# GNN kernel: resident x for the first node phase, fewer padded edge steps, and reordered work in the node phases

A Trainium2 kernel in raw Bass, reviewed for correctness before it was run.

## The reference

~~~python
import numpy as np
import jax
import jax.numpy as jnp
def _softmax(x, axis=-1):
    return jax.nn.softmax(x, axis=axis)
def _gelu(x):
    return jax.nn.gelu(x, approximate=True)
def _silu(x):
    return jax.nn.silu(x)
def _sigmoid(x):
    return jax.nn.sigmoid(x)
def _layernorm(x, axis=-1, eps=1e-05):
    m = jnp.mean(x, axis=axis, keepdims=True)
    v = jnp.var(x, axis=axis, keepdims=True)
    return (x - m) / jnp.sqrt(v + eps)
def _scatter_add(tgt, idx, src, axis=0):
    return tgt.at[idx].add(src)
def _segment_sum(src, seg, n):
    return jax.ops.segment_sum(src, seg, n)
kernel_name = 'mk_gnn_resnorm_d2_gnn_r8_034087'
def setup_inputs(seed: int=0):
    np.random.seed(seed)
    _w = jnp.asarray
    def _rec_inputs():
        import jax
        import jax.numpy as jnp
        _gk = jax.random.key(seed)
        x = -0.0003713 + 1 * jax.random.normal(jax.random.fold_in(_gk, 1), (6250, 256), jnp.float32)
        src = jax.random.randint(jax.random.fold_in(_gk, 2), (200000,), 0, 6250, jnp.int32)
        dst = jax.random.randint(jax.random.fold_in(_gk, 3), (200000,), 0, 6250, jnp.int32)
        _o = jnp.argsort(dst, stable=True)
        src = src[_o]
        dst = dst[_o]
        edge_attr_16 = 0.000254156 + 0.999948 * jax.random.normal(jax.random.fold_in(_gk, 11), (200000, 16), jnp.float32)
        return (x, src, dst, edge_attr_16)
    x, src, dst, edge_attr_16 = _rec_inputs()
    def _L0_gnn_setup():
        import jax, jax.numpy as jnp
        import numpy as np
        N = 6250
        E = 100000
        F = 256
        H = 8
        C1 = 32
        C2 = 32
        ED = 16
        NEG_SLOPE = 0.2
        def gat_conv(x, src, dst, edge_attr, W, att_src, att_dst, W_e, att_e, bias, n_nodes):
            Hh, C = att_src.shape
            xp = (x @ W).reshape(-1, Hh, C)
            a_src = jnp.einsum('nhc,hc->nh', xp, att_src)
            a_dst = jnp.einsum('nhc,hc->nh', xp, att_dst)
            w_e = jnp.einsum('dhc,hc->dh', W_e.reshape(-1, Hh, C), att_e)
            a_edge = edge_attr @ w_e
            alpha = a_src[src] + a_dst[dst] + a_edge
            alpha = jax.nn.leaky_relu(alpha, NEG_SLOPE)
            m = jax.lax.stop_gradient(jax.ops.segment_max(alpha, dst, num_segments=n_nodes))
            ex = jnp.exp(alpha - m[dst])
            denom = jax.ops.segment_sum(ex, dst, num_segments=n_nodes)
            alpha = ex / (denom[dst] + 1e-16)
            msg = xp[src] * alpha[:, :, None]
            out = jax.ops.segment_sum(msg, dst, num_segments=n_nodes)
            return out.reshape(n_nodes, Hh * C) + bias
        key = jax.random.key(seed)
        ks = jax.random.split(key, 16)
        s = 0.05
        f32 = jnp.float32
        return {'x': jax.random.normal(ks[0], (N, F), f32), 'edge_index': jax.random.randint(ks[1], (2, E), 0, N, dtype=jnp.int32), 'edge_attr': jax.random.normal(ks[2], (E, ED), f32), 'W1': jax.random.normal(ks[3], (F, H * C1), f32) * s, 'att_src1': jax.random.normal(ks[4], (H, C1), f32) * s, 'att_dst1': jax.random.normal(ks[5], (H, C1), f32) * s, 'W_e1': jax.random.normal(ks[6], (ED, H * C1), f32) * s, 'att_e1': jax.random.normal(ks[7], (H, C1), f32) * s, 'b1': jnp.zeros((H * C1,), f32), 'W2': jax.random.normal(ks[8], (H * C1, H * C2), f32) * s, 'att_src2': jax.random.normal(ks[9], (H, C2), f32) * s, 'att_dst2': jax.random.normal(ks[10], (H, C2), f32) * s, 'W_e2': jax.random.normal(ks[11], (ED, H * C2), f32) * s, 'att_e2': jax.random.normal(ks[12], (H, C2), f32) * s, 'b2': jnp.zeros((H * C2,), f32)}
    _L0_gnn_all = _L0_gnn_setup()
    _L0_gnn_in = {k: v for k, v in _L0_gnn_all.items() if k in ('W1', 'att_src1', 'att_dst1', 'W_e1', 'att_e1', 'b1', 'W2', 'att_src2', 'att_dst2', 'W_e2', 'att_e2', 'b2')}
    del _L0_gnn_all
    def _L1_gnn_setup():
        import jax, jax.numpy as jnp
        import numpy as np
        N_NODES = 3125
        N_EDGES = 50000
        D_IN = 256
        D_OUT = 256
        HEADS = 8
        HEAD_DIM = D_OUT // HEADS
        NEG_SLOPE = 0.2
        LN_EPS = 1e-05
        def layer_norm(x, g, b):
            mu = jnp.mean(x, axis=-1, keepdims=True)
            var = jnp.mean((x - mu) ** 2, axis=-1, keepdims=True)
            return (x - mu) * jax.lax.rsqrt(var + LN_EPS) * g + b
        def gelu_tanh(x):
            c = np.sqrt(2.0 / np.pi).astype(np.float32)
            return 0.5 * x * (1.0 + jnp.tanh(c * (x + 0.044715 * x ** 3)))
        key = jax.random.key(seed)
        ks = jax.random.split(key, 16)
        s_in = 1.0 / np.sqrt(D_IN)
        s_out = 1.0 / np.sqrt(D_OUT)
        s_ff = 1.0 / np.sqrt(4 * D_OUT)
        return {'x': jax.random.normal(ks[0], (N_NODES, D_IN), jnp.float32), 'edge_index': jax.random.randint(ks[1], (2, N_EDGES), 0, N_NODES, jnp.int64), 'W': jax.random.normal(ks[2], (D_IN, HEADS * HEAD_DIM), jnp.float32) * s_in, 'att_src': jax.random.normal(ks[3], (HEADS, HEAD_DIM), jnp.float32) * s_out, 'att_dst': jax.random.normal(ks[4], (HEADS, HEAD_DIM), jnp.float32) * s_out, 'bias': jnp.zeros((D_OUT,), jnp.float32), 'W_res': jax.random.normal(ks[5], (D_IN, D_OUT), jnp.float32) * s_in, 'ln1_g': jnp.ones((D_IN,), jnp.float32), 'ln1_b': jnp.zeros((D_IN,), jnp.float32), 'ln2_g': jnp.ones((D_OUT,), jnp.float32), 'ln2_b': jnp.zeros((D_OUT,), jnp.float32), 'ffn_w1': jax.random.normal(ks[6], (D_OUT, 4 * D_OUT), jnp.float32) * s_out, 'ffn_b1': jnp.zeros((4 * D_OUT,), jnp.float32), 'ffn_w2': jax.random.normal(ks[7], (4 * D_OUT, D_OUT), jnp.float32) * s_ff, 'ffn_b2': jnp.zeros((D_OUT,), jnp.float32)}
    _L1_gnn_all = _L1_gnn_setup()
    _L1_gnn_in = {k: v for k, v in _L1_gnn_all.items() if k in ('W', 'att_src', 'att_dst', 'bias', 'W_res', 'ln1_g', 'ln1_b', 'ln2_g', 'ln2_b', 'ffn_w1', 'ffn_b1', 'ffn_w2', 'ffn_b2')}
    del _L1_gnn_all
    return {'x': x, 'src': src, 'dst': dst, 'edge_attr_16': edge_attr_16, 'L0_gnn_W1': _L0_gnn_in['W1'], 'L0_gnn_att_src1': _L0_gnn_in['att_src1'], 'L0_gnn_att_dst1': _L0_gnn_in['att_dst1'], 'L0_gnn_W_e1': _L0_gnn_in['W_e1'], 'L0_gnn_att_e1': _L0_gnn_in['att_e1'], 'L0_gnn_b1': _L0_gnn_in['b1'], 'L0_gnn_W2': _L0_gnn_in['W2'], 'L0_gnn_att_src2': _L0_gnn_in['att_src2'], 'L0_gnn_att_dst2': _L0_gnn_in['att_dst2'], 'L0_gnn_W_e2': _L0_gnn_in['W_e2'], 'L0_gnn_att_e2': _L0_gnn_in['att_e2'], 'L0_gnn_b2': _L0_gnn_in['b2'], 'L1_gnn_W': _L1_gnn_in['W'], 'L1_gnn_att_src': _L1_gnn_in['att_src'], 'L1_gnn_att_dst': _L1_gnn_in['att_dst'], 'L1_gnn_bias': _L1_gnn_in['bias'], 'L1_gnn_W_res': _L1_gnn_in['W_res'], 'L1_gnn_ln1_g': _L1_gnn_in['ln1_g'], 'L1_gnn_ln1_b': _L1_gnn_in['ln1_b'], 'L1_gnn_ln2_g': _L1_gnn_in['ln2_g'], 'L1_gnn_ln2_b': _L1_gnn_in['ln2_b'], 'L1_gnn_ffn_w1': _L1_gnn_in['ffn_w1'], 'L1_gnn_ffn_b1': _L1_gnn_in['ffn_b1'], 'L1_gnn_ffn_w2': _L1_gnn_in['ffn_w2'], 'L1_gnn_ffn_b2': _L1_gnn_in['ffn_b2']}
def reference(x, src, dst, edge_attr_16, L0_gnn_W1, L0_gnn_att_src1, L0_gnn_att_dst1, L0_gnn_W_e1, L0_gnn_att_e1, L0_gnn_b1, L0_gnn_W2, L0_gnn_att_src2, L0_gnn_att_dst2, L0_gnn_W_e2, L0_gnn_att_e2, L0_gnn_b2, L1_gnn_W, L1_gnn_att_src, L1_gnn_att_dst, L1_gnn_bias, L1_gnn_W_res, L1_gnn_ln1_g, L1_gnn_ln1_b, L1_gnn_ln2_g, L1_gnn_ln2_b, L1_gnn_ffn_w1, L1_gnn_ffn_b1, L1_gnn_ffn_w2, L1_gnn_ffn_b2):
    import jax
    import jax.numpy as jnp
    def _L0_gnn_ref(x, edge_index, edge_attr, W1, att_src1, att_dst1, W_e1, att_e1, b1, W2, att_src2, att_dst2, W_e2, att_e2, b2):
        import jax, jax.numpy as jnp
        import numpy as np
        N = 6250
        E = 100000
        F = 256
        H = 8
        C1 = 32
        C2 = 32
        ED = 16
        NEG_SLOPE = 0.2
        def gat_conv(x, src, dst, edge_attr, W, att_src, att_dst, W_e, att_e, bias, n_nodes):
            Hh, C = att_src.shape
            xp = (x @ W).reshape(-1, Hh, C)
            a_src = jnp.einsum('nhc,hc->nh', xp, att_src)
            a_dst = jnp.einsum('nhc,hc->nh', xp, att_dst)
            w_e = jnp.einsum('dhc,hc->dh', W_e.reshape(-1, Hh, C), att_e)
            a_edge = edge_attr @ w_e
            alpha = a_src[src] + a_dst[dst] + a_edge
            alpha = jax.nn.leaky_relu(alpha, NEG_SLOPE)
            m = jax.lax.stop_gradient(jax.ops.segment_max(alpha, dst, num_segments=n_nodes))
            ex = jnp.exp(alpha - m[dst])
            denom = jax.ops.segment_sum(ex, dst, num_segments=n_nodes)
            alpha = ex / (denom[dst] + 1e-16)
            msg = xp[src] * alpha[:, :, None]
            out = jax.ops.segment_sum(msg, dst, num_segments=n_nodes)
            return out.reshape(n_nodes, Hh * C) + bias
        src, dst = (edge_index[0], edge_index[1])
        h = jax.nn.relu(x)
        h = gat_conv(h, src, dst, edge_attr, W1, att_src1, att_dst1, W_e1, att_e1, b1, N)
        h = jax.nn.relu(h)
        h = gat_conv(h, src, dst, edge_attr, W2, att_src2, att_dst2, W_e2, att_e2, b2, N)
        return h + x
    def _L1_gnn_ref(x, edge_index, W, att_src, att_dst, bias, W_res, ln1_g, ln1_b, ln2_g, ln2_b, ffn_w1, ffn_b1, ffn_w2, ffn_b2):
        import jax, jax.numpy as jnp
        import numpy as np
        N_NODES = 3125
        N_EDGES = 50000
        D_IN = 256
        D_OUT = 256
        HEADS = 8
        HEAD_DIM = D_OUT // HEADS
        NEG_SLOPE = 0.2
        LN_EPS = 1e-05
        def layer_norm(x, g, b):
            mu = jnp.mean(x, axis=-1, keepdims=True)
            var = jnp.mean((x - mu) ** 2, axis=-1, keepdims=True)
            return (x - mu) * jax.lax.rsqrt(var + LN_EPS) * g + b
        def gelu_tanh(x):
            c = np.sqrt(2.0 / np.pi).astype(np.float32)
            return 0.5 * x * (1.0 + jnp.tanh(c * (x + 0.044715 * x ** 3)))
        N = x.shape[0]
        xn = layer_norm(x, ln1_g, ln1_b)
        loops = jnp.arange(N, dtype=edge_index.dtype)
        src = jnp.concatenate([edge_index[0], loops])
        dst = jnp.concatenate([edge_index[1], loops])
        h = (xn @ W).reshape(N, HEADS, HEAD_DIM)
        a_src = jnp.einsum('nhd,hd->nh', h, att_src)
        a_dst = jnp.einsum('nhd,hd->nh', h, att_dst)
        e = jax.nn.leaky_relu(a_src[src] + a_dst[dst], NEG_SLOPE)
        emax = jax.ops.segment_max(e, dst, num_segments=N)
        ee = jnp.exp(e - emax[dst])
        denom = jax.ops.segment_sum(ee, dst, num_segments=N)
        alpha = ee / denom[dst]
        msg = h[src] * alpha[:, :, None]
        agg = jax.ops.segment_sum(msg, dst, num_segments=N)
        out = agg.reshape(N, HEADS * HEAD_DIM) + xn @ W_res + bias
        out = layer_norm(out, ln2_g, ln2_b)
        ff = gelu_tanh(out @ ffn_w1 + ffn_b1) @ ffn_w2 + ffn_b2
        return out + ff
    edge_index = jnp.stack([src, dst])
    x = _layernorm(x + _L0_gnn_ref(x, edge_index, edge_attr_16, L0_gnn_W1, L0_gnn_att_src1, L0_gnn_att_dst1, L0_gnn_W_e1, L0_gnn_att_e1, L0_gnn_b1, L0_gnn_W2, L0_gnn_att_src2, L0_gnn_att_dst2, L0_gnn_W_e2, L0_gnn_att_e2, L0_gnn_b2), axis=-1)
    x = _layernorm(x + _L1_gnn_ref(x, edge_index, L1_gnn_W, L1_gnn_att_src, L1_gnn_att_dst, L1_gnn_bias, L1_gnn_W_res, L1_gnn_ln1_g, L1_gnn_ln1_b, L1_gnn_ln2_g, L1_gnn_ln2_b, L1_gnn_ffn_w1, L1_gnn_ffn_b1, L1_gnn_ffn_w2, L1_gnn_ffn_b2), axis=-1)
    return x
_drawn_inputs = setup_inputs
def setup_inputs(seed=0):
    import zlib
    import numpy as np
    out = dict(_drawn_inputs(seed))
    spreads = {'L0_gnn_b1': (0.0, 0.1),
     'L0_gnn_b2': (0.0, 0.1),
     'L1_gnn_bias': (0.0, 0.1),
     'L1_gnn_ln1_g': (1.0, 0.2),
     'L1_gnn_ln1_b': (0.0, 0.1),
     'L1_gnn_ln2_g': (1.0, 0.2),
     'L1_gnn_ln2_b': (0.0, 0.1),
     'L1_gnn_ffn_b1': (0.0, 0.1),
     'L1_gnn_ffn_b2': (0.0, 0.1)}
    factors = {'edge_attr_16': 8.0,
     'L0_gnn_att_src1': 28.14,
     'L0_gnn_att_dst1': 64.0,
     'L0_gnn_W_e1': 8.0,
     'L0_gnn_att_e1': 8.0,
     'L0_gnn_att_src2': 52.693,
     'L0_gnn_att_dst2': 64.0,
     'L0_gnn_W_e2': 8.0,
     'L0_gnn_att_e2': 8.0,
     'L1_gnn_att_dst': 3.601}
    for name, (base, spread) in spreads.items():
        noise = np.random.default_rng([zlib.crc32(name.encode()), seed]).standard_normal(out[name].shape)
        drawn = base * np.exp(spread * noise) if base else spread * noise
        out[name] = jnp.asarray(drawn.astype(out[name].dtype))
    for name, factor in factors.items():
        out[name] = (out[name] * factor).astype(out[name].dtype)
    return out
~~~

## The kernel before

This version passed the check below.

Parts that the change does not touch are left out, as marked.

~~~python
import numpy as np
import concourse.bass as bass
from concourse import mybir
from contextlib import ExitStack
F32 = mybir.dt.float32
I32 = mybir.dt.int32
I16 = mybir.dt.int16
BF16 = mybir.dt.bfloat16
ALU = mybir.AluOpType
ACT = mybir.ActivationFunctionType
AX = mybir.AxisListType
N, E, F, H, C, ED = 6250, 200000, 256, 8, 32, 16
P = 128
HX = C + 1
ROW = H * HX
MSG = ROW + H + 1
WINDOWS = -(-N // P)
TILES = WINDOWS + WINDOWS % 2
PAIRS = TILES // 2
NP = TILES * P
STEP = 512
J = STEP // P
S = 4
SLOTS = 3
STEPS = -(-(-(-E // STEP) + WINDOWS) // (S * SLOTS)) * (S * SLOTS)
MACROS = STEPS // S
ROUNDS = MACROS // SLOTS
EP = E + 2 * STEP
NO_NODE = 1 << 14
CP = 125
CC = E // CP
FF = 4 * F
FT = FF // P
KT = F // P
BIG = 1e30
VB1, VB2, VBIAS, VG1, VE1, VG2, VE2, VFB2 = range(8)
class Chain:
    def __init__(self, sem):
        self.sem, self.base, self.k, self.it, self.per = sem, 0, 0, None, 0
    def enter(self, it, first, per):
        self.base += self.k - first * per
        self.k, self.it, self.per = 0, it, per
    def leave(self, end):
        assert self.k == self.per, (self.k, self.per)
        self.base += end * self.per
        self.k, self.it, self.per = 0, None, 0
    def inc(self, ins):
        ins.then_inc(self.sem, 1)
        self.k += 1
        return self.k
    def wait(self, eng, k=None):
        k = self.k if k is None else k
        eng.wait_ge(self.sem, self.base + k if self.it is None else self.it * self.per + (self.base + k))
def build(nc, A, out):
    with ExitStack() as ctx:
        def sb(name, shape, dt=F32):
            return ctx.enter_context(nc.sbuf_tensor(name, shape, dt))
        def phase(run, *args):
            sems = []
            def sem(name):
                sems.append(nc.alloc_semaphore(name=name))
                return sems[-1]
            run(nc, sem, *args)
            nc.clear_and_free_semaphores(sems)
            nc.all_engine_barrier()
        htab = [nc.dram_tensor(f"htab{l}", [NP, ROW], F32).ap() for l in range(3)]
        x1_dram = nc.dram_tensor("x1_dram", [NP, F], F32).ap()
        res_dram = nc.dram_tensor("res_dram", [NP, F], F32).ap()
        link_dram = nc.dram_tensor("link_dram", [EP], F32).ap()
        m = {}
        m["acc"] = sb("acc", [P, TILES, H, HX])
        m["acc_max"] = sb("acc_max", [P, TILES, H])
        m["a_dst"] = sb("a_dst", [P, TILES, H])
        m["a_dst3"] = sb("a_dst3", [P, TILES, 3, H], BF16)
        m["ident"] = sb("ident", [P, P])
        m["iota"] = sb("iota", [P, P])
        m["pidx"] = sb("pidx", [P, 1])
        m["last_row"] = sb("last_row", [P, S, J])
        m["w_base"] = sb("w_base", [P, STEPS])
        m["w_of"] = sb("w_of", [1, STEPS], I32)
        m["e_of"] = sb("e_of", [1, STEPS], I32)
        m["wx"] = [sb(f"wx{l}", [P, KT, ROW + H]) for l in range(3)]
        m["wres"] = sb("wres", [P, KT, F])
        m["webd"] = sb("webd", [S * ED, 2, S, H])
        m["vec"] = sb("vec", [P, 8, F])
        m["fb1"] = sb("fb1", [P, FT])
        m["gbuf"] = sb("gbuf", [P, SLOTS, S, J, MSG])
        m["onehot"] = sb("onehot", [P, SLOTS, S * J, P])
        m["onehot_t"] = sb("onehot_t", [P, SLOTS, S, STEP], BF16)
        m["dst_all"] = sb("dst_all", [P, S, STEP], I32)
        m["ea"] = sb("ea", [S * ED, SLOTS, STEP])
        m["rec"] = sb("rec", [P, SLOTS, S, J, 4], I32)
        psum = ctx.enter_context(nc.psum_tensor("psum", [P, 8, 512], F32))
        phase(setup, A, m, psum, link_dram)
        for l in range(3):
            phase(nodes_in, A, m, psum, l, htab, x1_dram, res_dram)
            phase(edges, A, m, psum, l, htab, link_dram)
        phase(nodes_out, A, m, psum, x1_dram, res_dram, out)
def scratch(m, sizes):
    flat = m["gbuf"][:, :, :, :, :].rearrange("p a b c d -> p (a b c d)")
    at, got = 0, {}
    for name, shape in sizes.items():
        n = int(np.prod(shape))
        v = flat[:, at:at + n]
        if len(shape) == 2:
            v = v.rearrange("p (a b) -> p a b", a=shape[0])
        elif len(shape) == 3:
            v = v.rearrange("p (a b c) -> p a b c", a=shape[0], b=shape[1])
        got[name] = v
        at += n
    assert at <= SLOTS * S * J * MSG, at
    return got
def setup(nc, sem, A, m, psum, link_dram):
    v = scratch(m, {"w_raw": (3, KT, F), "att": (8, F), "prod": (KT, F), "we_raw": (2, F),
                    "we": (2, H), "mask": (S, H), "ones": (P,), "thr": (1,), "istep": (STEPS,),
                    "cnt": (WINDOWS,), "diff": (WINDOWS,), "tri": (WINDOWS,), "size": (1,), "steps": (1,),
                    "coef": (1,), "coef_b": (P,), "first": (1,), "tmp": (1,)})
    reached = m["onehot"][:, 2, :, :].rearrange("p a b -> p (a b)")[:, 0:STEPS]
    dst_raw = m["onehot"][0:CP, 0, :, :].rearrange("p a b -> p (a b)").bitcast(I32)[:, 0:CC]
    dst_16 = m["onehot"][0:CP, 1, :, :].rearrange("p a b -> p (a b)").bitcast(I16)[:, 0:CC]
    junk_16 = m["onehot_t"][0:CP, 0, :, :].rearrange("p a b -> p (a b)").bitcast(I16)[:, 0:CC]
    dst_next = m["dst_all"][0:CP, :, :].rearrange("p a b -> p (a b)")[:, 0:CC]
    link = m["onehot_t"][0:CP, 1:3, :, :].rearrange("p a b c -> p (a b c)").bitcast(F32)[:, 0:CC]
    edge_links = m["rec"][0:1, :, :, :, :].rearrange("p a b c d -> p (a b c d)").bitcast(F32)
    ints = m["dst_all"][0:WINDOWS, 0, 0:2]
    next_in, link_ready, link_out = sem("next_in"), sem("link_ready"), sem("link_out")
    dst_in, w_in, const, ps_done = sem("dst_in"), sem("w_in"), sem("const"), sem("setup_pe")
    dv, pool_own = sem("setup_dve"), sem("setup_pool")
    to_pe = sem("setup_to_pe")
    with nc.Block() as block:
        @block.sync
        def _(sp):
# ... lines 133 to 151 left out
            sp.dma_start(link_dram[0:1].rearrange("(a n) -> a n", a=1), edge_links[:, 0:1]).then_inc(link_out, 16)
            rest, at = EP - E - 1, E + 1
            while rest:
                n = min(rest, SLOTS * S * J * 4)
                sp.dma_start(link_dram[at:at + n].rearrange("(a n) -> a n", a=1), edge_links[:, 0:n]
                             ).then_inc(link_out, 16)
                rest, at = rest - n, at + n
            sp.wait_ge(link_out, 16 * (2 + -(-(EP - E - 1) // (SLOTS * S * J * 4))))
            sp.wait_ge(w_in, 16 * (3 + 8 + 2 * S + 1 + 8 + 1))
# ... lines 161 to 190 left out
        def _(dve):
            ch = Chain(dv)
            V = nc.vector
# ... lines 194 to 227 left out
            ch.wait(dve)
            V.tensor_scalar(reached[0:WINDOWS, :], v["istep"][0:WINDOWS, :], v["first"][0:WINDOWS, 0:1], None,
                            ALU.is_ge).then_inc(to_pe, 1)
            dve.wait_ge(ps_done, 3)
            ch.inc(V.tensor_scalar(m["w_base"][:, :], psum[:, 3, 0:STEPS], 1.0, float(P), ALU.subtract, ALU.mult))
            ch.inc(V.tensor_scalar(m["w_of"][:, :], psum[0:1, 3, 0:STEPS], 1.0, None, ALU.subtract))
            first_edge = m["onehot"][0:1, 2, 8:16, :].rearrange("p a b -> p (a b)")[:, 0:STEPS]
            ch.inc(V.scalar_tensor_tensor(first_edge, v["istep"][0:1, :], float(STEP), psum[0:1, 2, 0:STEPS],
                                          ALU.mult, ALU.add))
            ch.wait(dve)
            ch.inc(V.tensor_scalar(m["e_of"][:, :], first_edge, float(E), None, ALU.min))
            dve.wait_ge(w_in, 16 * (3 + 8 + 2 * S + 1 + 8 + 1))
            for l in range(3):
                for k in range(KT):
                    raw = v["w_raw"][:, l, k, :]
                    heads = m["wx"][l][:, k, 0:ROW].rearrange("p (h x) -> p h x", x=HX)
                    ch.inc(V.tensor_copy(heads[:, :, 0:C], raw.rearrange("p (h c) -> p h c", c=C)))
                    for d in range(2):
                        ch.inc(V.tensor_tensor(v["prod"][:, d, :], raw, v["att"][:, 2 * l + d, :], ALU.mult))
                        ch.wait(dve)
                        to = heads[:, :, C:HX].rearrange("p h o -> p (h o)") if d == 0 else m["wx"][l][:, k, ROW:ROW + H]
                        ch.inc(V.reduce_sum(to, v["prod"][:, d, :].rearrange("p (h c) -> p h c", c=C), axis=AX.X))
                        ch.wait(dve)
            K = S * ED
# ... lines 252 to 260 left out
        def _(pe):
            T = nc.tensor
            pe.wait_ge(to_pe, 1)
            T.matmul(psum[0:WINDOWS, 0, 0:1], v["diff"][0:CP, :], v["ones"][0:CP, 0:1]).then_inc(ps_done, 1)
            pe.wait_ge(to_pe, 2)
            T.matmul(psum[0:WINDOWS, 1, 0:1], v["tri"][0:WINDOWS, :], v["steps"][0:WINDOWS, :]).then_inc(ps_done, 1)
            pe.wait_ge(to_pe, 3)
            T.matmul(psum[:, 2, 0:STEPS], v["coef_b"][0:WINDOWS, :], reached[0:WINDOWS, :])
            T.matmul(psum[:, 3, 0:STEPS], v["ones"][0:WINDOWS, :], reached[0:WINDOWS, :]).then_inc(ps_done, 1)
def load_pair(dram, i):
    return dram[bass.ds(i * (2 * P), 2 * P), :].rearrange("(b p) c -> p b c", p=P)
def is_later(i):
    return not isinstance(i, int) or i > 0
def pairs(eng, body):
    body(0)
    with eng.Fori(1, PAIRS - 1) as i:
        body(i)
    body(PAIRS - 1)
def has_next(i):
    return not isinstance(i, int) or i < PAIRS - 1
def nodes_in(nc, sem, A, m, psum, l, htab, x1_dram, res_dram):
    v = scratch(m, {"x_in": (2, F), "h_in": (2, F), "h_t": (2, KT, P), "row": (2, ROW), "den": (2, H),
                    "y": (2, F), "stat": (2, 6), "mv": (2, 2), "rstd": (2, 1), "mv2": (2, 2), "rstd2": (2, 1),
                    "x2b": (2, F), "xn": (2, F), "res": (2, F), "self": (2, H), "zeros": (2, ROW), "eps": (1,)})
    n = f"_n{l}"
    (x_in, row_out, x1_out, res_out, x_used, act_ready, h_tr, h_t_ready, proj, row_ready, proj_used, own, x1_ready,
     var_ready, std_ready, res_ready, pre_ready) = (
        sem(k + n) for k in ("x_in", "row_out", "x1_out", "res_out", "x_used", "act_ready", "h_tr", "h_t_ready",
                             "proj", "row_ready", "proj_used", "dve", "x1_ready", "var_ready", "std_ready",
                             "res_ready", "pre_ready"))
    x_freed = act_ready if l == 0 else x_used
    with nc.Block() as block:
        def store_rows(eng, i):
            eng.wait_ge(row_ready, i + 1)
            eng.nop(nofuse=True)
            eng.dma_start(load_pair(htab[l], i), v["row"]).then_inc(row_out, 16)
        @block.sync
        def _(sp):
            def body(i):
                if l != 1 and has_next(i):
                    sp.wait_ge(x_freed, i + 1)
                    sp.nop(nofuse=True)
                    sp.dma_start(v["x_in"], load_pair(A["x"], i + 1)).then_inc(x_in, 16)
                if l == 2:
                    sp.wait_ge(x1_ready, i + 1)
                    sp.nop(nofuse=True)
                    sp.dma_start(load_pair(x1_dram, i), v["y"]).then_inc(x1_out, 16)
                else:
                    store_rows(sp, i)
            if l != 1:
                sp.dma_start(v["x_in"], load_pair(A["x"], 0)).then_inc(x_in, 16)
            pairs(sp, body)
            sp.wait_ge(x1_out if l == 2 else row_out, 16 * PAIRS)
            sp.nop(nofuse=True)
        @block.gpsimd
        def _(pool):
            if l != 2:
                return
            def body(i):
                pool.wait_ge(res_ready, i + 1)
                pool.nop(nofuse=True)
                pool.dma_start(load_pair(res_dram, i), v["res"]).then_inc(res_out, 16)
                store_rows(pool, i)
            pairs(pool, body)
            pool.wait_ge(res_out, 16 * PAIRS)
            pool.wait_ge(row_out, 16 * PAIRS)
        @block.scalar
        def _(act):
            def activations(i):
                if l == 0:
                    act.wait_ge(x_in, i * 16 + 16)
                    src = v["x_in"]
                else:
                    act.wait_ge(pre_ready, i + 1)
                    src = v["y"]
                nc.scalar.activation(v["h_in"], src, ACT.Relu).then_inc(act_ready, 1)
            def deviations(i, q):
                act.wait_ge(var_ready, i * 2 + (q + 1))
                mv, rs = (v["mv"], v["rstd"]) if q == 0 else (v["mv2"], v["rstd2"])
                nc.scalar.activation(rs, mv[:, :, 1:2], ACT.Sqrt, bias=v["eps"][:, 0:1]).then_inc(std_ready, 1)
            def body(i):
                for b in range(2):
                    act.wait_ge(h_tr, i * 2 + (b + 1))
                    if is_later(i):
                        act.wait_ge(proj, i * 2 + (b - 1))
                    nc.scalar.activation(v["h_t"][:, b, :, :], psum[:, b, 0:F].rearrange("p (k n) -> p k n", k=KT),
                                         ACT.Copy).then_inc(h_t_ready, 1)
                if has_next(i):
                    if l < 2:
                        activations(i + 1)
                    else:
                        deviations(i + 1, 0)
                act.wait_ge(proj, i * 2 + 2)
                if is_later(i):
                    act.wait_ge(row_out, i * 16)
                nc.scalar.activation(v["row"], psum[:, 2:4, 0:ROW], ACT.Copy).then_inc(row_ready, 1)
                if l == 2 and has_next(i):
                    deviations(i + 1, 1)
            act.wait_ge(own, 1)
            if l < 2:
                activations(0)
            else:
                deviations(0, 0)
                deviations(0, 1)
            pairs(act, body)
        @block.tensor
        def _(pe):
            def body(i):
                pe.wait_ge(act_ready, i + 1)
                for b in range(2):
                    if is_later(i):
                        pe.wait_ge(h_t_ready, i * 2 + (b - 1))
                    for k in range(KT):
                        last = nc.tensor.transpose(psum[:, b, k * P:(k + 1) * P],
                                                   v["h_in"][:, b, k * P:(k + 1) * P], m["ident"][:, :])
                    last.then_inc(h_tr, 1)
                for b in range(2):
                    pe.wait_ge(h_t_ready, i * 2 + (b + 1))
                    if b == 0 and is_later(i):
                        pe.wait_ge(row_ready, i)
                        pe.wait_ge(proj_used, i)
                    for k in range(KT):
                        last = nc.tensor.matmul(psum[:, 2 + b, 0:ROW + H], v["h_t"][:, b, k, :],
                                                m["wx"][l][:, k, :], start=k == 0, stop=k == KT - 1)
                    if l == 2:
                        for k in range(KT):
                            last = nc.tensor.matmul(psum[:, 4 + b, 0:F], v["h_t"][:, b, k, :], m["wres"][:, k, :],
                                                    start=k == 0, stop=k == KT - 1)
                    last.then_inc(proj, 1)
            pairs(pe, body)
        @block.vector
        def _(dve):
            ch = Chain(own)
            V = nc.vector
            def heads(i):
                return m["acc"][:, bass.ds(i * 2, 2), :, :].rearrange("p b h x -> p (b h) x")
            def maxima(i):
                return m["acc_max"][:, bass.ds(i * 2, 2), :]
            def on_both(row):
                return m["vec"][:, row, :].unsqueeze(1).to_broadcast([P, 2, F])
            def normalised(i):
                acc, den = heads(i), v["den"].rearrange("p b h -> p (b h)")
                ch.inc(V.tensor_scalar(den, acc[:, :, C:HX].rearrange("p h o -> p (h o)"), 1e-16, None, ALU.add))
                ch.wait(dve)
                ch.inc(V.reciprocal(den, den))
                ch.wait(dve)
                if l == 1 and is_later(i):
                    dve.wait_ge(act_ready, i)
                if l == 2 and is_later(i):
                    dve.wait_ge(x1_out, i * 16)
                ch.inc(V.tensor_tensor(v["y"].rearrange("p b (h c) -> p (b h) c", c=C), acc[:, :, 0:C],
                                       den.unsqueeze(2).to_broadcast([P, 2 * H, C]), ALU.mult))
                ch.wait(dve)
            def stats(src, mv):
                for b in range(2):
                    ch.inc(V.bn_stats(v["stat"][:, b, :], src[:, b, :]))
# ... lines 417 to 419 left out
                V.bn_aggr(v[mv][:, 1, :], v["stat"][:, 1, :]).then_inc(var_ready, 1)
            def standardised(out, src, mv, rs, i, q):
                dve.wait_ge(std_ready, i * 2 + (q + 1))
                ch.inc(V.reciprocal(v[rs], v[rs]))
# ... lines 424 to 428 left out
            def before(i):
                normalised(i)
                V.tensor_tensor(v["y"], v["y"], on_both(VB1), ALU.add).then_inc(pre_ready, 1)
                ch.inc(V.tensor_copy(heads(i).rearrange("p h x -> p (h x)"), v["zeros"].rearrange("p b c -> p (b c)")))
                ch.inc(V.tensor_scalar(maxima(i), v["zeros"][:, :, 0:H], -BIG, None, ALU.add))
            def logits_out(i):
                dve.wait_ge(proj, i * 2 + 2)
                dve.wait_ge(row_ready, i + 1)
                to = m["a_dst"][:, bass.ds(i * 2, 2), :]
                ch.inc(V.tensor_copy(to, psum[:, 2:4, ROW:ROW + H]))
                if l == 2:
                    acc = m["acc"][:, bass.ds(i * 2, 2), :, :].rearrange("p b h x -> p b (h x)")
                    ch.inc(V.tensor_copy(acc, psum[:, 2:4, 0:ROW]))
                    if is_later(i):
                        dve.wait_ge(res_out, i * 16)
                    V.tensor_tensor(v["res"], psum[:, 4:6, 0:F], on_both(VBIAS), ALU.add).then_inc(res_ready, 1)
                    ch.wait(dve)
                    a_src = heads(i)[:, :, C:HX].rearrange("p h o -> p (h o)")
# ... lines 447 to 449 left out
                    ch.inc(V.scalar_tensor_tensor(maxima(i).rearrange("p b h -> p (b h)"), e, 0.2, e, ALU.mult,
                                                  ALU.max))
                    ch.inc(V.tensor_scalar(a_src, v["zeros"][:, 0, 0:2 * H], 1.0, None, ALU.add))
                    dve.wait_ge(res_ready, i + 1)
                ch.wait(dve)
                dve.sem_inc(proj_used, 1)
            def first_norm(i):
                dve.wait_ge(x_in, i * 16 + 16)
                V.scalar_tensor_tensor(v["x2b"], v["x_in"], 2.0, on_both(VB2), ALU.mult, ALU.add).then_inc(x_used, 1)
                normalised(i)
                dve.wait_ge(x_used, i + 1)
                ch.inc(V.tensor_tensor(v["y"], v["y"], v["x2b"], ALU.add))
                ch.wait(dve)
                stats(v["y"], "mv")
            def second_norm(i):
                standardised(v["y"], v["y"], "mv", "rstd", i, 0)
                dve.sem_inc(x1_ready, 1)
                stats(v["y"], "mv2")
            def affine(i):
                xn = v["xn"]
                standardised(xn, v["y"], "mv2", "rstd2", i, 1)
                ch.inc(V.tensor_tensor(xn, xn, on_both(VG1), ALU.mult))
                ch.wait(dve)
                if is_later(i):
                    dve.wait_ge(h_tr, i * 2)
                V.tensor_tensor(v["h_in"], xn, on_both(VE1), ALU.add).then_inc(act_ready, 1)
            def body(i):
                if has_next(i):
                    if l == 1:
                        before(i + 1)
                    elif l == 2:
                        first_norm(i + 1)
                        second_norm(i + 1)
                logits_out(i)
                if l == 2 and has_next(i):
                    affine(i + 1)
            ch.inc(V.memset(v["eps"], 1e-5))
            ch.inc(V.memset(v["zeros"], 0.0))
            ch.wait(dve)
            if l == 1:
                before(0)
            elif l == 2:
                first_norm(0)
                second_norm(0)
                affine(0)
            k0 = ch.k
            body(0)
            per = ch.k - k0
            with dve.Fori(1, PAIRS - 1) as i:
                ch.enter(i, 1, per)
                body(i)
                ch.leave(PAIRS - 1)
            body(PAIRS - 1)
            ch.wait(dve)
def edges(nc, sem, A, m, psum, l, htab, link_dram):
    n = f"_e{l}"
    has_ea = l < 2
    rec_in = [sem(f"rec_in{k}" + n) for k in range(SLOTS)]
    gathered = [sem(f"gathered{k}" + n) for k in range(SLOTS)]
    link_in = [sem(f"link_in{k}" + n) for k in range(SLOTS)]
    ea_in = [sem(f"ea_in{k}" + n) for k in range(SLOTS)]
    (dst_all_in, split_ready, nid_ready, rec_used, onehot_t_ready, onehot_ready, pre_ready, alpha_ready, alpha_t,
     alpha_t_sb, max_ready, max_back, max_used, diff_ready, exp_ready, weighted, summed, merged, rescale_ready,
     rescaled, own, act_own) = (
        sem(k + n) for k in ("dst_all_in", "split_ready", "nid_ready", "rec_used", "onehot_t_ready", "onehot_ready",
                             "pre_ready", "alpha_ready", "alpha_t", "alpha_t_sb", "max_ready", "max_back", "max_used",
                             "diff_ready", "exp_ready", "weighted", "summed", "merged", "rescale_ready", "rescaled",
                             "dve", "act"))
    gbuf, rec, onehot, onehot_t = m["gbuf"], m["rec"], m["onehot"], m["onehot_t"]
    psA = psum[:, 0, 0:J * S * H]
    psT = psum[0:S * H, 1, :]
    psR = psum[:, 2, 0:J * S * H]
    psM = psum[:, 4:8, :]
    with ExitStack() as ctx:
        def sb(name, shape, dt=F32):
            return ctx.enter_context(nc.sbuf_tensor(name + n, shape, dt))
# ... lines 526 to 528 left out
        flag = sb("flag", [P, SLOTS, S, J])
        alpha = sb("alpha", [P, J, S * H])
        asum = sb("asum", [P, J, S * H])
        dif = sb("dif", [P, J, S * H])
        aT = sb("aT", [S * H, STEP])
        fwd = sb("fwd", [S * H, STEP])
        mx = sb("mx", [S * H, STEP])
        link = sb("link", [S * H, SLOTS, STEP + 1])
        part_max = sb("part_max", [P, S, H])
        untouched = sb("untouched", [P, S])
        old_max = sb("old_max", [P, S, H])
        new_max = sb("new_max", [P, S, H])
        d12 = sb("d12", [P, 2, S, H])
        r12 = sb("r12", [P, 2, S, H])
        part = sb("part", [P, S, H, HX])
        def rounds(eng, body, chain=None, per=0):
            for k in range(SLOTS):
                body(0, k)
            with eng.Fori(1, ROUNDS - 1) as i:
                if chain:
                    chain.enter(i, 1, per)
                for k in range(SLOTS):
                    body(i, k)
                if chain:
                    chain.leave(ROUNDS - 1)
            for k in range(SLOTS):
                body(ROUNDS - 1, k)
        def has(i, k, d):
            return not isinstance(i, int) or 0 <= SLOTS * i + k + d < MACROS
        def ahead(i, k, d):
            return (i + (k + d) // SLOTS, (k + d) % SLOTS)
        def windows_of(eng, M, macros=1):
            _, w = nc.values_load_multi_w_load_instructions(m["w_of"][0:1, bass.ds(M * S, macros * S)],
                                                            engines=[eng], min_val=0, max_val=WINDOWS - 1)
            return w
        with nc.Block() as block:
            @block.sync
            def _(sp):
                def body(i, k):
                    M = i * SLOTS + k
                    _, at = nc.values_load_multi_w_load_instructions(
                        m["e_of"][0:1, bass.ds(M * S, S)], engines=[mybir.EngineType.SP], min_val=0, max_val=E)
                    if has(i, k, -SLOTS):
                        sp.wait_ge(gathered[k], i * (16 * S * J))
                        sp.nop(nofuse=True)
                        sp.wait_ge(rec_used, M - (SLOTS - 1))
                        sp.nop(nofuse=True)
                    for s in range(S):
                        sp.dma_start(rec[:, k, s, :, :].rearrange("p j f -> p (j f)"),
                                     A["records"][bass.ds(at[s], STEP), :].rearrange("(p j) f -> p (j f)", j=J)
                                     ).then_inc(rec_in[k], 16)
                    if has(i, k, -1):
                        sp.wait_ge(onehot_t_ready, M)
                        sp.nop(nofuse=True)
                    for s in range(S):
                        sp.dma_start(m["dst_all"][:, s, :], A["dst"][bass.ds(at[s], STEP)].partition_broadcast(P)
                                     ).then_inc(dst_all_in, 16)
                    if has_ea:
# ... lines 587 to 589 left out
                        for s in range(S):
                            sp.dma_start(m["ea"][ED * s:ED * s + ED, k, :], A["ea_t"][:, bass.ds(at[s], STEP)]
                                         ).then_inc(ea_in[k], 16)
                    if has(i, k, -SLOTS):
                        sp.wait_ge(max_ready, M - (SLOTS - 1))
                        sp.nop(nofuse=True)
                    for s in range(S):
                        sp.dma_start(link[H * s:H * s + H, k, :],
                                     link_dram[bass.ds(at[s], STEP + 1)].partition_broadcast(H)
                                     ).then_inc(link_in[k], 16)
                rounds(sp, body)
            @block.gpsimd
            def _(pool):
                def body(i, k):
                    M = i * SLOTS + k
# ... lines 605 to 616 left out
            def _(act):
                ch = Chain(act_own)
                G = nc.scalar
# ... lines 620 to 658 left out
                def body(i, k):
                    M = i * SLOTS + k
# ... lines 661 to 679 left out
            def _(pe):
                T = nc.tensor
# ... lines 682 to 722 left out
                def body(i, k):
                    M = i * SLOTS + k
# ... lines 725 to 742 left out
            def _(dve):
                ch = Chain(own)
                V = nc.vector
# ... lines 746 to 793 left out
                def add_sources(i, k, M):
# ... lines 795 to 800 left out
                    V.scalar_tensor_tensor(alpha[:, :, :], asum[:, :, :], 0.2, asum[:, :, :], ALU.mult,
                                           ALU.max).then_inc(alpha_ready, 1)
                def segment_maxima(i, k, M):
                    dve.wait_ge(link_in[k], i * (16 * S) + 16 * S)
# ... lines 805 to 807 left out
                    V.tensor_tensor_scan(mx[:, ::-1], link[:, k, :0:-1], fwd[:, ::-1], -BIG,
                                         ALU.add, ALU.max).then_inc(max_ready, 1)
                def differences(k, M):
                    dve.wait_ge(alpha_ready, M + 1)
# ... lines 812 to 823 left out
                def body(i, k):
                    M = i * SLOTS + k
# ... lines 826 to 869 left out
                M = MACROS - 1
# ... lines 871 to 874 left out
def nodes_out(nc, sem, A, m, psum, x1_dram, res_dram, out):
# ... lines 876 to 883 left out
    with nc.Block() as block:
        @block.sync
        def _(sp):
            sp.dma_start(v["res"], load_pair(res_dram, 0)).then_inc(res_in, 16)
            sp.dma_start(v["w1"], A["L1_gnn_ffn_w1"].rearrange("(k p) c -> p k c", p=P)).then_inc(w_in, 16)
            sp.dma_start(v["w2"], A["L1_gnn_ffn_w2"].rearrange("(k p) c -> p k c", p=P)).then_inc(w_in, 16)
            def body(i):
# ... lines 891 to 894 left out
                if has_next(i):
                    sp.wait_ge(res_used, i + 1)
                    sp.nop(nofuse=True)
                    sp.dma_start(v["res"], load_pair(res_dram, i + 1)).then_inc(res_in, 16)
            pairs(sp, body)
        @block.gpsimd
        def _(pool):
# ... lines 902 to 905 left out
            pairs(pool, body)
            pool.wait_ge(stored, 16 * PAIRS)
        @block.scalar
        def _(act):
            def deviations(i, ready, mv, rs, done):
                act.wait_ge(ready, i + 1)
                nc.scalar.activation(v[rs], v[mv][:, :, 1:2], ACT.Sqrt, bias=v["eps"][:, 0:1]).then_inc(done, 1)
            def transposed(i):
                act.wait_ge(o_tr, i + 1)
                nc.scalar.activation(v["o_t"], psum[:, 0, :].rearrange("p (k n) -> p k n", k=KT),
                                     ACT.Copy).then_inc(o_t_ready, 1)
            def body(i):
                for f in range(FT):
                    act.wait_ge(up, i * FT + (f + 1))
                    if f == 0 and is_later(i):
                        act.wait_ge(down, i * 2)
                    nc.scalar.activation(v["g"][:, f, :], psum[:, 1 + f % 3, 0:2 * P], ACT.Gelu_apprx_tanh,
                                         bias=m["fb1"][:, f:f + 1]).then_inc(gelu, 1)
                if is_later(i):
                    deviations(i - 1, var2, "mv2", "rstd2", std2)
                if has_next(i):
                    deviations(i + 1, var, "mv", "rstd", std)
                    transposed(i + 1)
            act.wait_ge(own, 1)
            deviations(0, var, "mv", "rstd", std)
            transposed(0)
            pairs(act, body)
            deviations(PAIRS - 1, var2, "mv2", "rstd2", std2)
        @block.tensor
        def _(pe):
            T = nc.tensor
            def transposes(i):
# ... lines 938 to 940 left out
                for b in range(2):
                    for k in range(KT):
                        last = T.transpose(psum[:, 0, (2 * k + b) * P:(2 * k + b + 1) * P],
                                           v["o"][:, b, k * P:(k + 1) * P], m["ident"][:, :])
                last.then_inc(o_tr, 1)
            def body(i):
                pe.wait_ge(o_t_ready, i + 1)
                for f in range(FT):
                    if f >= 3:
                        pe.wait_ge(gelu, i * FT + (f - 2))
                    for k in range(KT):
                        last = T.matmul(psum[:, 1 + f % 3, 0:2 * P], v["w1"][:, k, f * P:(f + 1) * P],
                                        v["o_t"][:, k, :], start=k == 0, stop=k == KT - 1)
                    last.then_inc(up, 1)
                for b in range(2):
                    if b == 0 and is_later(i):
                        pe.wait_ge(down_used, i)
                    for f in range(FT):
                        if b == 0:
                            pe.wait_ge(gelu, i * FT + (f + 1))
                        last = T.matmul(psum[:, 4 + b, 0:F], v["g"][:, f, b * P:(b + 1) * P], v["w2"][:, f, :],
                                        start=f == 0, stop=f == FT - 1)
                    last.then_inc(down, 1)
                if has_next(i):
                    transposes(i + 1)
            transposes(0)
            pe.wait_ge(w_in, 32)
            pairs(pe, body)
        @block.vector
        def _(dve):
            ch = Chain(own)
            V = nc.vector
            def on_both(row):
                return m["vec"][:, row, :].unsqueeze(1).to_broadcast([P, 2, F])
            def stats(src, stat, mv, done):
                for b in range(2):
                    ch.inc(V.bn_stats(v[stat][:, b, :], src[:, b, :]))
                ch.wait(dve)
                dve.nop(nofuse=True)
                V.bn_aggr(v[mv][:, 0, :], v[stat][:, 0, :])
                V.bn_aggr(v[mv][:, 1, :], v[stat][:, 1, :]).then_inc(done, 1)
            def attention(i):
                acc = m["acc"][:, bass.ds(i * 2, 2), :, :].rearrange("p b h x -> p (b h) x")
                den, o = v["den"].rearrange("p b h -> p (b h)"), v["o"]
                ch.inc(V.reciprocal(den, acc[:, :, C:HX].rearrange("p h o -> p (h o)")))
                ch.wait(dve)
                if is_later(i):
                    dve.wait_ge(o_tr, i)
                ch.inc(V.tensor_tensor(o.rearrange("p b (h c) -> p (b h) c", c=C), acc[:, :, 0:C],
                                       den.unsqueeze(2).to_broadcast([P, 2 * H, C]), ALU.mult))
                ch.wait(dve)
                dve.wait_ge(res_in, i * 16 + 16)
                V.tensor_tensor(o, o, v["res"], ALU.add).then_inc(res_used, 1)
                dve.wait_ge(res_used, i + 1)
                stats(o, "stat", "mv", var)
# ... lines 996 to 1052 left out
def kernel(**inputs):
# ... lines 1054 to 1069 left out
    A = {k: nc.dram_tensor(f"in_{k}", v.shape, mybir.dt.from_np(v.dtype), kind="ExternalInput").ap()
         for k, v in arrays.items()}
    out = nc.dram_tensor("out_0", [NP, F], F32, kind="ExternalOutput").ap()
# ... lines 1073 to 1076 left out
~~~

## The change

The change removes waiting in the node phases and wasted steps in the edge phase. The first node phase loads all of x into SBUF in five large DMAs, with its small buffers moved into the idle `onehot` memory, and Pool turns chunk completions into a per-pair count. The third node phase finishes the second norm's affine before it evacuates the previous projections, and the output phase transposes the next pair between its two down projections. The edge step count is rounded to a multiple of four instead of twelve, with an unrolled tail for the macros that do not fill a round.

~~~diff
--- before.py
+++ after.py
@@ -16,16 +16,17 @@
 MSG = ROW + H + 1
 WINDOWS = -(-N // P)
 TILES = WINDOWS + WINDOWS % 2
 PAIRS = TILES // 2
+CHUNKS = max(c for c in range(1, 6) if PAIRS % c == 0)
 NP = TILES * P
 STEP = 512
 J = STEP // P
 S = 4
 SLOTS = 3
-STEPS = -(-(-(-E // STEP) + WINDOWS) // (S * SLOTS)) * (S * SLOTS)
+STEPS = -(-(-(-E // STEP) + WINDOWS) // S) * S
 MACROS = STEPS // S
-ROUNDS = MACROS // SLOTS
+ROUNDS = (MACROS - 3) // SLOTS
 EP = E + 2 * STEP
 NO_NODE = 1 << 14
 CP = 125
 CC = E // CP
@@ -95,10 +96,13 @@
         for l in range(3):
             phase(nodes_in, A, m, psum, l, htab, x1_dram, res_dram)
             phase(edges, A, m, psum, l, htab, link_dram)
         phase(nodes_out, A, m, psum, x1_dram, res_dram, out)
-def scratch(m, sizes):
-    flat = m["gbuf"][:, :, :, :, :].rearrange("p a b c d -> p (a b c d)")
+def scratch(m, sizes, where="gbuf"):
+    if where == "gbuf":
+        flat = m["gbuf"][:, :, :, :, :].rearrange("p a b c d -> p (a b c d)")
+    else:
+        flat = m["onehot"][:, :, :, :].rearrange("p a b c -> p (a b c)")
     at, got = 0, {}
     for name, shape in sizes.items():
         n = int(np.prod(shape))
         v = flat[:, at:at + n]
@@ -107,9 +111,9 @@
         elif len(shape) == 3:
             v = v.rearrange("p (a b c) -> p a b c", a=shape[0], b=shape[1])
         got[name] = v
         at += n
-    assert at <= SLOTS * S * J * MSG, at
+    assert at <= SLOTS * S * J * (MSG if where == "gbuf" else P), at
     return got
 def setup(nc, sem, A, m, psum, link_dram):
     v = scratch(m, {"w_raw": (3, KT, F), "att": (8, F), "prod": (KT, F), "we_raw": (2, F),
                     "we": (2, H), "mask": (S, H), "ones": (P,), "thr": (1,), "istep": (STEPS,),
@@ -278,43 +282,55 @@
     body(PAIRS - 1)
 def has_next(i):
     return not isinstance(i, int) or i < PAIRS - 1
 def nodes_in(nc, sem, A, m, psum, l, htab, x1_dram, res_dram):
-    v = scratch(m, {"x_in": (2, F), "h_in": (2, F), "h_t": (2, KT, P), "row": (2, ROW), "den": (2, H),
+    v = scratch(m, {"x_all": (TILES, F)}) if l == 0 else {}
+    v.update(scratch(m, {"x_in": (2, F), "h_in": (2, F), "h_t": (2, KT, P), "row": (2, ROW), "den": (2, H),
                     "y": (2, F), "stat": (2, 6), "mv": (2, 2), "rstd": (2, 1), "mv2": (2, 2), "rstd2": (2, 1),
-                    "x2b": (2, F), "xn": (2, F), "res": (2, F), "self": (2, H), "zeros": (2, ROW), "eps": (1,)})
+                    "x2b": (2, F), "xn": (2, F), "res": (2, F), "self": (2, H), "zeros": (2, ROW), "eps": (1,)},
+                     "onehot" if l == 0 else "gbuf"))
     n = f"_n{l}"
+    chunk_in = [sem(f"x_in{c}" + n) for c in range(CHUNKS if l == 0 else 0)]
     (x_in, row_out, x1_out, res_out, x_used, act_ready, h_tr, h_t_ready, proj, row_ready, proj_used, own, x1_ready,
      var_ready, std_ready, res_ready, pre_ready) = (
         sem(k + n) for k in ("x_in", "row_out", "x1_out", "res_out", "x_used", "act_ready", "h_tr", "h_t_ready",
                              "proj", "row_ready", "proj_used", "dve", "x1_ready", "var_ready", "std_ready",
                              "res_ready", "pre_ready"))
-    x_freed = act_ready if l == 0 else x_used
     with nc.Block() as block:
         def store_rows(eng, i):
             eng.wait_ge(row_ready, i + 1)
             eng.nop(nofuse=True)
             eng.dma_start(load_pair(htab[l], i), v["row"]).then_inc(row_out, 16)
         @block.sync
         def _(sp):
             def body(i):
-                if l != 1 and has_next(i):
-                    sp.wait_ge(x_freed, i + 1)
+                if l == 2 and has_next(i):
+                    sp.wait_ge(x_used, i + 1)
                     sp.nop(nofuse=True)
                     sp.dma_start(v["x_in"], load_pair(A["x"], i + 1)).then_inc(x_in, 16)
                 if l == 2:
                     sp.wait_ge(x1_ready, i + 1)
                     sp.nop(nofuse=True)
                     sp.dma_start(load_pair(x1_dram, i), v["y"]).then_inc(x1_out, 16)
                 else:
                     store_rows(sp, i)
-            if l != 1:
+            if l == 0:
+                n = TILES // CHUNKS
+                for c in range(CHUNKS):
+                    sp.dma_start(v["x_all"][:, c * n:(c + 1) * n, :],
+                                 A["x"][c * n * P:(c + 1) * n * P, :].rearrange("(t p) c -> p t c", p=P)
+                                 ).then_inc(chunk_in[c], 16)
+            if l == 2:
                 sp.dma_start(v["x_in"], load_pair(A["x"], 0)).then_inc(x_in, 16)
             pairs(sp, body)
             sp.wait_ge(x1_out if l == 2 else row_out, 16 * PAIRS)
             sp.nop(nofuse=True)
         @block.gpsimd
         def _(pool):
+            if l == 0:
+                for c in range(CHUNKS):
+                    pool.wait_ge(chunk_in[c], 16)
+                    pool.sem_inc(x_in, PAIRS // CHUNKS)
             if l != 2:
                 return
             def body(i):
                 pool.wait_ge(res_ready, i + 1)
@@ -327,10 +343,10 @@
         @block.scalar
         def _(act):
             def activations(i):
                 if l == 0:
-                    act.wait_ge(x_in, i * 16 + 16)
-                    src = v["x_in"]
+                    act.wait_ge(x_in, i + 1)
+                    src = v["x_all"][:, bass.ds(i * 2, 2), :]
                 else:
                     act.wait_ge(pre_ready, i + 1)
                     src = v["y"]
                 nc.scalar.activation(v["h_in"], src, ACT.Relu).then_inc(act_ready, 1)
@@ -349,14 +365,13 @@
                     if l < 2:
                         activations(i + 1)
                     else:
                         deviations(i + 1, 0)
+                        deviations(i + 1, 1)
                 act.wait_ge(proj, i * 2 + 2)
                 if is_later(i):
                     act.wait_ge(row_out, i * 16)
                 nc.scalar.activation(v["row"], psum[:, 2:4, 0:ROW], ACT.Copy).then_inc(row_ready, 1)
-                if l == 2 and has_next(i):
-                    deviations(i + 1, 1)
             act.wait_ge(own, 1)
             if l < 2:
                 activations(0)
             else:
@@ -479,11 +494,10 @@
                         before(i + 1)
                     elif l == 2:
                         first_norm(i + 1)
                         second_norm(i + 1)
+                        affine(i + 1)
                 logits_out(i)
-                if l == 2 and has_next(i):
-                    affine(i + 1)
             ch.inc(V.memset(v["eps"], 1e-5))
             ch.inc(V.memset(v["zeros"], 0.0))
             ch.wait(dve)
             if l == 1:
@@ -543,17 +557,17 @@
         part = sb("part", [P, S, H, HX])
         def rounds(eng, body, chain=None, per=0):
             for k in range(SLOTS):
                 body(0, k)
-            with eng.Fori(1, ROUNDS - 1) as i:
+            with eng.Fori(1, ROUNDS) as i:
                 if chain:
                     chain.enter(i, 1, per)
                 for k in range(SLOTS):
                     body(i, k)
                 if chain:
-                    chain.leave(ROUNDS - 1)
-            for k in range(SLOTS):
-                body(ROUNDS - 1, k)
+                    chain.leave(ROUNDS)
+            for M in range(ROUNDS * SLOTS, MACROS):
+                body(M // SLOTS, M % SLOTS)
         def has(i, k, d):
             return not isinstance(i, int) or 0 <= SLOTS * i + k + d < MACROS
         def ahead(i, k, d):
             return (i + (k + d) // SLOTS, (k + d) % SLOTS)
@@ -960,10 +974,10 @@
                             pe.wait_ge(gelu, i * FT + (f + 1))
                         last = T.matmul(psum[:, 4 + b, 0:F], v["g"][:, f, b * P:(b + 1) * P], v["w2"][:, f, :],
                                         start=f == 0, stop=f == FT - 1)
                     last.then_inc(down, 1)
-                if has_next(i):
-                    transposes(i + 1)
+                    if b == 0 and has_next(i):
+                        transposes(i + 1)
             transposes(0)
             pe.wait_ge(w_in, 32)
             pairs(pe, body)
         @block.vector
~~~

## The check

The check is the build for the chip, then a run in the instruction-level simulator with its race detector on. The run must end, and the outputs must be finite and agree with the reference within bounds. The ways it can end:

A. it passes
B. a data race: two accesses to the same memory (SBUF, PSUM or DRAM) that nothing orders, a PSUM bank conflict among them
C. a semaphore race: a wait that different increments can meet, or an increment or clear that is not ordered with a wait and can change what the wait sees
D. deadlock or hang: instructions wait on each other for ever, whether the build finds the cycle, the simulator stops, or the run times out
E. NaN or inf turns up in an output or on the way
F. wrong values: finite, but they differ from the reference by more than the check allows
G. a read of memory that was never written or still holds another tile's data, or an access out of bounds
H. the build refuses the kernel: no space, an operand or instruction that the hardware rules do not allow, or a check of the builder such as low-precision accumulation
I. the chip stops the program with an error

## The review, before the run

**Edge trip counts.** `WINDOWS` is 49 and 391 + 49 = 440, so `STEPS` falls from 444 to 440. `MACROS` is 110 and `ROUNDS` is (110 - 3) // 3 = 35.
- Bodies run for macros 0–2, then 3–104 in `Fori(1, ROUNDS)`, then 105–109 in the tail, so each runs once.
- The last tail calls are (36, 0) and (36, 1). Slots 0 and 1 get 37 loads and slot 2 gets 36. A wait such as `link_in[k], i * (16 * S) + 16 * S` asks for 37·64 at i = 36, which is what arrives.
- `has` is always true for a symbolic `i`. The last looped macro is 104 and five follow, so a lookahead that was legal with three is still legal.
- `chain.leave(ROUNDS)` matches the new loop end.
- The last `w_of`/`e_of` slice is 436:440, in bounds. At most 439 real steps exist, and padding reads from E within `EP`. 440 fp32 columns fit a PSUM bank.
- The DVE epilogue after `M = MACROS - 1` is not shown. The last macro is now in slot 1, not 2, so a hard-coded last slot there would be wrong. With about 415 real steps expected, the last macros are padding.

**Scratch.** `x_all` needs 50·256 = 12800 of 13104 elements in `gbuf`. The other buffers total 4697 of 6144 in `onehot`. The two regions are disjoint. Setup's use of `onehot` and the edge phase's use lie behind phase barriers. SP waits for every `row_out` before the phase ends.

**x load, l = 0.** Chunk c covers tiles 10c–10c+9, which are pairs 5c–5c+4. Each DMA has its own semaphore.
- Pool waits for 16 and then runs `pool.sem_inc(x_in, PAIRS // CHUNKS)`, adding 5 each time, 25 in total.
- ACT's `x_in, i + 1` is therefore met only after the pair's chunk has landed. A single engine increments `x_in`, in order, and ACT's last wait is for 25, so the final clear is ordered.
- The largest dynamic slice is 48:50. `x_all` is never overwritten, so dropping `x_freed` is safe. `h_in` is still guarded by both `h_tr` waits.

**l = 2 order.** DVE now runs first_norm(i+1), second_norm(i+1), affine(i+1), logits_out(i).
- affine(i+1) needs `std_ready` 2i+4. ACT now provides it before its `proj` wait. Left in its old place, ACT would wait there for `row_ready` work first, but no cycle arises either way.
- affine(i+1) also needs `h_tr` 2i+2. Those transposes follow PE's matmuls for pair i-1, which need `proj_used` i-1 from logits_out(i-2), already finished.
- ACT's row write for pair i needs `row_out` 16i. Pool stores that row after logits_out(i-1), also finished. No cycle.
- The projection banks 2–5 stay full longer, but PE still waits for `row_ready` and `proj_used` before refilling them. DVE reads banks 2 and 3 only after `row_ready`, so the same-bank collision that the Trainium skill's "PSUM — Partial Sum Buffer" describes is excluded.
- `y` is held by `x1_out`, and `xn`, `mv2` and `rstd2` by DVE order plus `std_ready` and `var_ready`. The number of chain increments per trip is unchanged.

**nodes_out transposes.** They write bank 0 between complete groups in banks 4 and 5, so no accumulation group is disturbed. Bank 0 was drained before `o_t_ready, i + 1`. ACT overwrites `o_t` only after `o_tr`, which PE signals after the up matmuls.

The new dependence is that down(i, b=1) waits for o(i+1). DVE must therefore produce o(i+1) without waiting for that second down group. Its body is not shown, but two signs support this. `attention` waits explicitly for `o_tr`, which would be redundant after down(i), and ACT handles `var2` of pair i-1 beside `var` of pair i+1. ACT's deviation for i+1 comes after gelu(i) and the `var2` deviation of pair i-1, and waits for `var` of pair i+1. The `res` load for i+1 follows SP's unseen lines 891–894, which would have to avoid waiting for down(i).

**Numerics.** No arithmetic changes, and only padding steps vanish.

**Least trust:** the transposes between the two down groups, because the DVE order is unseen. The unseen edge epilogue comes second.

A 79%, B 4%, C 3%, D 8%, E 1%, F 2%, G 1%, H 2%, I 0%.

Forecast: A.

## The result

The version passed the check.

## Which parts matter

Each of these was run through the same check:

- the change without its part at lines 291 to 310 (from `x_freed = act_ready if l == 0 else x_used`) of the kernel before: failed with a semaphore race ("SemaphoreRace: Activation (I-421) waits for semaphore $105 x_in_n0 >= 1, which can be met part-way through SP (I-366) (incremented it to 16): on hardware the wait may pass before all of it has landed.")
- the change without its part at lines 317 to 332 (from `if l != 2:`) of the kernel before: deadlocked ("DeadlockException: Deadlock detected! / simulate(): machine quiescent with 34 timeline(s) still parked — deadlock: /   core 0 I-372: parked on SemWait { wait: SyncWait { sync_type: semaphore, id: 114, ant_name: Some("row_ready_n0"), wait_mode: sem_ge_imm, wait_value: Some(1), wait_reg: None }, receive_overhead_ns: 0 }")

## Why

**The x load of the first node phase.** This is the part the two partial runs decide. SP sends five DMAs, each with its own completion count, `).then_inc(chunk_in[c], 16)`. Pool waits for the whole count, `pool.wait_ge(chunk_in[c], 16)`, and then runs `pool.sem_inc(x_in, PAIRS // CHUNKS)`. There are 25 pairs and 5 chunks, so `x_in` goes 5, 10, 15, 20, 25. Chunk c holds tiles 10c to 10c+9, which are pairs 5c to 5c+4. ACT's `act.wait_ge(x_in, i + 1)` therefore passes for a pair only after its chunk has fully landed, and the last pair needs exactly 25.

With the old SP side kept, SP adds 16 to `x_in` by DMA while ACT waits for `i + 1`. The tool refused that wait: it "can be met part-way through SP (I-366) (incremented it to 16)". Here the unit count is sound because at `l == 0` Pool alone adds to `x_in`, each time after a chunk's full 16.

With the old Pool and ACT side kept, SP counts into `chunk_in`, and nothing adds to `x_in` when `l == 0`. In code order ACT runs `activations(0)` before `body(0)`. It would wait there for `x_in` to reach 16 and never reach the `row` copy that raises `row_ready`. The reported wait, `row_ready_n0` at 1, fits SP's `store_rows(sp, 0)`. SP is the waiter, ACT the holder, and ACT's own wait has no producer. The three sides of this handoff have to change together.

**Memory.** `x_all` takes 12800 of 13104 elements in `gbuf`, and the small buffers take 4697 of 6144 in `onehot`. Leaving the small buffers in `gbuf` would have laid them over `x_all`, because each `scratch` call starts at 0 (not run). `x_all` is written once, so no wait for its reuse is needed.

**The third node phase.** `affine(i + 1)` now precedes `logits_out(i)` on DVE. It needs `std_ready` at 2i+4. ACT gives that in `deviations(i + 1, 1)`, before its wait on `proj` for pair i. It also needs `h_tr` at 2i+2. What those transposes and the PE work before them need from DVE directly is `act_ready` at i+1, from `affine(i)`, and `proj_used` at i-1, from `logits_out(i-2)`, both earlier in DVE order. None of these waits points forward.

**The output phase.** Transposing between the two `down` groups can let ACT copy the transposes of pair i+1 before the second group ends, but `g` is still read by the second group. ACT's `act.wait_ge(down, i * 2)` at `f == 0` asks for both groups of the previous pair before it overwrites `g`. Bank 0 was already emptied, since PE passed `pe.wait_ge(o_t_ready, i + 1)`.

**The edge trips.** 391 + 49 gives 440 steps and 110 macros. `ROUNDS` is 35, so the loop ends at macro 104 and the tail runs 105 to 109. Real steps cannot exceed 439 if each window takes its edge count over 512, rounded up; the setup lines that count them are not printed. Taking `MACROS // SLOTS` for `ROUNDS` would leave two macros after the loop, while `has` answers true for every symbolic `i`. A lookahead of three would then overrun (not run, and the lookahead distances are not printed).

**Not settled.** No run removed the l = 2 reordering, the output-phase move or the new step count on its own. For these the passing run shows only that the whole holds. The edge epilogue and part of the output-phase DVE order are not printed.

## On a chip

A simulator pass does not settle the accuracy of the `Sqrt` and `Gelu_apprx_tanh` activations on silicon; the Trainium skill's "ScalarE: Activation LUTs" says they are piecewise cubics with per-function error budgets, loosest for sqrt. Nothing shown gives a chip run, nor how much time the early x load and the reordering save there.

## The review in hindsight

The forecast of a pass was right. The deciding step was the x load: "Each DMA has its own semaphore" followed by the count of 5 per chunk and 25 in total, and the remark that a single engine increments `x_in`, in order. The two partial runs break exactly that handoff, one by letting a DMA count meet ACT's unit wait and one by leaving ACT's wait without a producer.

The review placed its least trust elsewhere, in the output-phase transposes. It argued that bank 0 and `o_t` are safe there but did not mention `g`, whose wait, `act.wait_ge(down, i * 2)`, is printed and unchanged. The next pair's `up` matmuls, which its gelu also waits for, still follow the second `down` group on PE, so the omission did not affect the forecast. Its caution about the unprinted DVE order and edge epilogue was fair, and no partial run tests either.

## What to carry to other kernels

When a wait changes from counting DMA completions to counting items, check that no DMA still adds to that semaphore: a DMA's 16 arrives in parts, and a smaller threshold can be met before the data has landed. Where another engine relays the count of several DMAs in flight one by one, check that it waits for each DMA's full 16, that each of those DMAs has its own semaphore, that nothing else adds to the item count, and whether the buffer is refilled while it is still read. Check the producer, the relay and the consumer together, since keeping the old SP side gave a semaphore race and keeping the old Pool and ACT sides gave a deadlock.
